# A change to a kernel

A Trainium2 kernel in raw Bass. Each change is traced through the code before it is run; then its result is given, and at the end why.

## The inputs

From the reference program:

~~~python
kernel_name = 'mk_gnn_preln_d4_gnn_r8_20fe96'
~~~

The reference program's inputs, by name, type and shape:

~~~text
x: float32 [6250, 128]
src: int32 [106250]
dst: int32 [106250]
L0_gnn_mlp_w1: float32 [256, 64]
L0_gnn_mlp_b1: float32 [64]
L0_gnn_mlp_w2: float32 [64, 1]
L0_gnn_mlp_b2: float32 [1]
L0_gnn_conv_w: float32 [128, 128]
L0_gnn_conv_b: float32 [128]
L1_gnn_W1: float32 [128, 256]
L1_gnn_b1: float32 [256]
L1_gnn_W2: float32 [256, 128]
L1_gnn_b2: float32 [128]
L2_gnn_Wm1: float32 [128, 256]
L2_gnn_bm1: float32 [256]
L2_gnn_Wm2: float32 [256, 128]
L2_gnn_bm2: float32 [128]
L2_gnn_Wn1: float32 [256, 256]
L2_gnn_bn1: float32 [256]
L2_gnn_Wn2: float32 [256, 128]
L2_gnn_bn2: float32 [128]
L3_gnn_W0: float32 [128, 128]
L3_gnn_b0: float32 [128]
L3_gnn_W1: float32 [128, 128]
L3_gnn_b1: float32 [128]
L3_gnn_W2: float32 [128, 128]
L3_gnn_b2: float32 [128]
~~~

## The kernel

This version passes the check below. Parts that the changes do not touch are left out, as marked.

~~~python
import concourse.bass as bass
from concourse import mybir
from contextlib import ExitStack
P = 128
N = 6250
E = 106250
D = 128
MH = 64
HID = 256
EPS = 1e-5
WIN_SHIFT = 7
NW = -(-N // P)
# ... lines 13 to 16 left out
T = -(-E // P)
TC = -(-T // P)
TPAD = TC * P
STEPS = T + NW - 1
S = 4
RING = 6
HELD = 8
SUMS = 4
LOW = 3
KEYS = 4
GROUPS = -(-STEPS // S)
KPAD = TPAD
FAR = 1 << 20
PARTS = 3
assert KPAD >= GROUPS * S and 1 << WIN_SHIFT == P
DB = -(-N // P)
SPARE = DB
BLOCKS = DB + 1
ROW_BITS, SRC_BITS = 13, 6
RUN = 2048
RUN_TILES = RUN // P
RUNS = -(-E // RUN)
SLOTS = RUNS - 1
RA = RUNS // S
COLS = RUNS * RUN_TILES
SCATTERS = COLS // S
EARLY = GROUPS * 2 // 3
DUMP = (1 << SRC_BITS) - 1
HALVES = ((0, 25), (25, DB))
# ... lines 46 to 53 stand in the diff
def pipeline(count, stages):
    for at in range(count + max(lag for lag, _ in stages)):
        for lag, stage in stages:
# ... lines 57 to 60 left out
        self.eng, self.sem, self.n = eng, sem, 0
# ... lines 62 to 66 left out
def build(nc, a, out):
    f32, i32, bf16, f16 = mybir.dt.float32, mybir.dt.int32, mybir.dt.bfloat16, mybir.dt.float16
    ALU, ACT, AX = mybir.AluOpType, mybir.ActivationFunctionType, mybir.AxisListType
    ENG = mybir.EngineType
    table = nc.dram_tensor("table", (NB * P, MH + D), f32, kind="Internal").ap()
    h_rows = nc.dram_tensor("h_rows", (GROUPS, P, S * D), f32, kind="Internal").ap()
    low_list = nc.dram_tensor("low_list", (KPAD, P), bf16, kind="Internal").ap()
    edge_list = [nc.dram_tensor(n, (TPAD, P), i32, kind="Internal").ap() for n in ("src_list", "dst_list")]
    key_list = nc.dram_tensor("key_list", (KPAD, P), f32, kind="Internal").ap()
    adj = nc.dram_tensor("adj", (BLOCKS * P << ROW_BITS, 1), f16, kind="Internal").ap()
    adj_rows = adj.rearrange("(w p r) o -> w p (r o)", p=P, r=1 << ROW_BITS)
    with ExitStack() as ctx, ExitStack() as early:
        def sb(name, shape, dt=f32, at=ctx):
            return at.enter_context(nc.sbuf_tensor(name, shape, dt))
        def sem(name):
            return ctx.enter_context(nc.semaphore(name))
        x = sb("x", [P, NB, D])
# ... lines 84 to 89 stand in the diff
        deg_ok = sb("deg_ok", [P, 2, NB])
        ident = sb("ident", [P, P])
        chunk = sb("chunk", [P, CB, D])
# ... lines 93 to 115 left out
        dst_mlp = sb("dst_mlp", [P, NB, PARTS, MH], bf16, early)
        key = sb("key", [P, KPAD], f32, early)
        key_row = sb("key_row", [P, KEYS, S, P], f32, early)
        chunk_of = sb("chunk_of", [P, KPAD], f32, early)
        chunk_iota = sb("chunk_iota", [P, PARTS, DB], f32, early)
        inv_parts = sb("inv_parts", [P, PARTS, DB], bf16, early)
# ... lines 122 to 124 left out
        keep = sb("keep", [P, 2, S], i32, early)
        dumped = sb("dumped", [P, 2, S], i32, early)
        dump = sb("dump", [P, S], i32, early)
        carry_p = sb("carry_p", [P, 1], f32, early)
        dump_f = sb("dump_f", [P, S], f32, early)
        pad = sb("pad", [P, 2], i32, early)
        first_weight = sb("first_weight", [P, P], f32, early)
        window_iota = sb("window_iota", [P, P], f32, early)
        window_iota_b = sb("window_iota_b", [P, P], bf16, early)
# ... lines 134 to 139 stand in the diff
        last_step = sb("last_step", [P, TC], f32, early)
        tile_iota = sb("tile_iota", [P, TC], f32, early)
        new_weight = sb("new_weight", [P, 2, S], f32, early)
        rest = sb("rest", [P, 2, S], f32, early)
        weight_parts = sb("weight_parts", [P, 2, S, PARTS + 1], bf16, early)
# ... lines 145 to 148 left out
        with ExitStack() as first:
            step_iota = sb("step_iota", [P, KPAD], f32, first)
            window_f = sb("window_f", [P, KPAD], f32, first)
            rows_n = sb("rows_n", [P, 2, TC, P], f32, first)
            src_nat = sb("src_nat", [P, KPAD], f32, first)
            dst_nat = sb("dst_nat", [P, KPAD], f32, first)
            changed = sb("changed", [P, KPAD], bf16, first)
            carried = sb("carried", [P, SLOTS * RUN_TILES], f32, first)
            spare_row = sb("spare_row", [P, SLOTS, RUN_TILES], f32, first)
            place_n = sb("place_n", [P, KPAD], i32, first)
        src_i, dst_i = (rows_n[:, e, :, :].rearrange("p c j -> p (c j)").bitcast(i32) for e in range(2))
        low_i = src_i.rearrange("p (c j) -> p c j", c=TC)
        low_b = rows_n[:, 1, :, :].rearrange("p c j -> p (c j)").bitcast(bf16)[:, 0:TC * P].rearrange("p (c j) -> p c j", c=TC)
        key_rows = src_nat[:, :].rearrange("p (c j) -> p c j", c=TC)
        with ExitStack() as turned:
# ... lines 164 to 167 left out
            inv_all = sb("inv_all", [P, S, PARTS, DB], f32, turned)
# ... lines 169 to 178 left out
        halves = sb("halves", [P, AR, HALF_C, P], f16)
        parts = [sb(f"parts{k}", [P, NB, PARTS, D], bf16) for k in range(2)]
        spare_parts = sb("spare_parts", [P, PARTS, D], bf16)
        summed_f = sb("summed_f", [P, D])
        source = sb("source", [P, 2, D])
# ... lines 184 to 192 left out
        rows_i = h.ap().rearrange("p b d -> p (b d)").bitcast(i32)[:, 0:2 * TC * P].rearrange(
            "p (e c j) -> p e c j", e=2, c=TC)
        reached = acc.ap().rearrange("p b d -> p (b d)")[:, 0:TC * KPAD].rearrange("p (c k) -> p c k", c=TC)
        rows_f = acc.ap().rearrange("p b d -> p (b d)")[:, 0:2 * TC * P].rearrange("p (e c j) -> p e c j", e=2, c=TC)
        ps = ctx.enter_context(nc.psum_tensor("ps", [P, 4096], f32))
        BANK = 512
        products = ps[:, 0:SUMS * BANK].rearrange("p (r s d) -> p r s d", r=SUMS, s=S)
        ps_onehot_t = ps[:, 0:2 * BANK].bitcast(bf16).rearrange("p (r n) -> p r n", r=2)[:, :, 0:S * P].rearrange(
            "p r (s e) -> p r s e", s=S)
        ps_mlp = ps[:, 4 * BANK:6 * BANK].rearrange("p (r s m) -> p r s m", r=2, m=MH)
        ps_deg = ps[:, 6 * BANK:6 * BANK + NW * (PARTS + 1)]
        ps_inv = ps[:, 4 * BANK:8 * BANK].rearrange("p (r h n) -> p r h n", r=2, h=2)[:, :, :, 0:S // 2 * PARTS * DB].rearrange(
            "p r h (s t c) -> p r h s t c", s=S // 2, t=PARTS)
        ps_t = ps[:, 0:CN]
        ps_out = ps[:, 2 * BANK:2 * BANK + CN].rearrange("p (b d) -> p b d", b=CB)
        ps_tile_halves = ps[:, 0:2 * BANK].rearrange("p (h k) -> p h k", h=2)[:, :, 0:KPAD // 2]
        ps_tile_t = ps[:, 2 * BANK:2 * BANK + TC]
        ps_edges = ps[:, 3 * BANK:3 * BANK + 2 * TC * P].rearrange("p (e k) -> p e k", e=2)
        ps_changes = ps[:, 3 * BANK:5 * BANK].rearrange("p (h k) -> p h k", h=2)[:, :, 0:KPAD // 2]
# ... lines 212 to 217 stand in the diff
        ps_up = ps[:, 4 * BANK:4 * BANK + 2 * D].rearrange("p (h d) -> p h d", h=2)
        ps_down = ps[:, 5 * BANK:5 * BANK + D]
        def signals(name):
# ... lines 221 to 235 left out
        GCN1 = dict(kind="gcn1", up=w_up["L1_gnn_W1"], up_b=b_col["L1_gnn_b1"], down=w_down["L1_gnn_W2"])
        MESSAGE = dict(kind="message", up=w_up["L2_gnn_Wm1"], up_b=b_col["L2_gnn_bm1"], down=w_down["L2_gnn_Wm2"])
        UPDATE = dict(kind="update", up=w_up2, up_b=b_col["L2_gnn_bn1"], down=w_down["L2_gnn_Wn2"])
# ... lines 239 to 241 left out
        LAYER = [GCN1, MESSAGE, UPDATE, GCN3A, GCN3B, GCN3C]
# ... lines 243 to 258 left out
        low_stored = sem("low_stored")
        inverses_split = sem("inverses_split")
# ... lines 261 to 266 stand in the diff
        nat_changes = sem("nat_changes")
        changed_set = sem("changed_set")
# ... lines 269 to 278 left out
        scattered = [sem(f"scattered{s}") for s in range(S)]
# ... lines 280 to 301 left out
        half_in = [sem(f"half_in{j}") for j in range(AR)]
        half_used = sem("half_used")
        merged = sem("merged")
        reduced = sem("reduced")
        spare_set = sem("spare_set")
# ... lines 307 to 313 left out
        tabled = sem("tabled")
# ... lines 315 to 323 left out
        def counted(p, g):
            first, many = (0, EARLY) if p == 0 else (EARLY, SCATTERS - EARLY)
            return range(first + many * g // GROUPS, first + many * (g + 1) // GROUPS)
# ... lines 327 to 331 left out
        def windows(g, engine):
            at = window_of[0:1, bass.ds(g * S, S)]
# ... lines 334 to 343 stand in the diff
        def _(sp):
            full = (TC - 1) * P
# ... lines 346 to 348 left out
            for e, name in enumerate(("src", "dst")):
                sp.dma_start(rows_i[:, e, 0:TC - 1, :],
                             a[name][0:full * P].rearrange("(c p j) -> p c j", p=P, j=P)).then_inc(rows_in, 16)
            sp.wait_ge(pads_set, 2)
            for e, name in enumerate(("src", "dst")):
                sp.dma_start(rows_i[0:rest_rows, e, TC - 1, :],
                             a[name][full * P:(full + rest_rows) * P].rearrange("(p j) -> p j", j=P)).then_inc(rows_in, 16)
                sp.dma_start(rows_i[rest_rows:rest_rows + 1, e, TC - 1, 0:E % P],
# ... lines 357 to 375 left out
            for g in range(GROUPS):
                rows_gathered(sp, g)
                sp.dma_start(h_rows[g].rearrange("p (s d) -> p s d", s=S), rows_0[:, g % RING, :, MH:MH + D]).then_inc(rows_kept[g % RING], 16)
                for n in counted(0, g + 3) if g + 3 < GROUPS else ():
                    load_keys(sp, n)
                if g % 4 == 0 and g // 4 < BLOCKS:
                    sp.dma_start(adj_rows[g // 4, :, 0:DB * P], zero16).then_inc(zeroed, 16)
                if g == 2:
                    sp.dma_start(adj_rows[0, :, DUMP * P:(DUMP + 1) * P], zero16[:, 0:P]).then_inc(zeroed, 16)
            for j in range(RING):
                sp.wait_ge(rows_kept[j], 16 * len(range(j, GROUPS, RING)))
            sp.wait_ge(inverses_split, 1)
            for g in range(GROUPS):
                after(sp, low_turned, g - LOW + 1)
                sp.dma_start(low_row[:, g % LOW, :], low_list[g * S:(g + 1) * S, :].rearrange("s e -> (s e)").partition_broadcast(P)
# ... lines 391 to 411 stand in the diff
                sp.wait_ge(out_set, b + 1)
                rows_here = min(P, N - b * P)
                sp.dma_start(out[b * P:b * P + rows_here, :], x[0:rows_here, b, :]).then_inc(out_stored, 16)
            sp.wait_ge(MLP["stored"], 32 * NC)
            sp.wait_ge(low_stored, 16)
# ... lines 417 to 419 left out
        def _(pool):
            nc.gpsimd.iota(step_iota[:, :], [[1, KPAD]], base=0, channel_multiplier=0,
                           allow_small_or_imprecise_dtypes=True).then_inc(iotas, 1)
            nc.gpsimd.iota(tile_iota[:, :], [[P, TC]], base=0, channel_multiplier=1,
# ... lines 424 to 426 left out
            nc.gpsimd.memset(ones[:, :], 1.0).then_inc(iotas, 1)
            pool.wait_ge(iotas, 4)
            nc.gpsimd.affine_select(out=ident[:, :], in_=ones[:, :], compare_op=ALU.is_equal, fill=0.0, base=0,
                                    pattern=[[-1, P]], channel_multiplier=1).then_inc(iotas, 1)
            nc.gpsimd.affine_select(out=upto[:, :], in_=ones[:, :], compare_op=ALU.is_ge, fill=0.0, base=0,
                                    pattern=[[1, P]], channel_multiplier=-1).then_inc(iotas, 1)
            nc.gpsimd.affine_select(out=first_weight[:, :], in_=ones[:, :], compare_op=ALU.is_ge, fill=512.0, base=0,
# ... lines 434 to 442 left out
            nc.gpsimd.iota(dump[:, :], [[1, S]], base=DUMP * P, channel_multiplier=1 << ROW_BITS).then_inc(iotas, 1)
# ... lines 444 to 463 left out
            def scatter(g):
                pool.wait_ge(deduped, g + 1)
                for s in range(S):
                    k = g * S + s
                    after(pool, scattered[s], 16 * g)
                    nc.gpsimd.indirect_dma_start(out=adj[:, :], out_offset=bass.IndirectOffsetOnAxis(ap=place[:, k:k + 1], axis=0),
                                                 in_=count16[:, k:k + 1], in_offset=None, compute_op=ALU.add).then_inc(scattered[s], 16)
            pool.wait_ge(MLP["stored"], 32 * NC)
            for g in range(GROUPS):
                gather(g)
            pool.wait_ge(zeroed, 16 * (BLOCKS + 1))
            for g in range(SCATTERS):
                scatter(g)
        @block.scalar
        def _(act):
            loads = [(w_mlp_cat[:, 0:MH], a["L0_gnn_mlp_w1"][0:D, :]), (w_mlp_cat[:, MH:2 * MH], a["L0_gnn_mlp_w1"][D:2 * D, :])]
            loads += [(w[:, :], a[n][:, :]) for n, w in list(w_conv.items()) + list(w_up.items())]
            loads += [(w[:, :, :], a[n].rearrange("(h p) d -> p h d", p=P)) for n, w in list(w_down.items()) + [("L2_gnn_Wn1", w_up2)]]
# ... lines 482 to 520 left out
            act.wait_ge(inverses, PARTS)
# ... lines 522 to 527 left out
            def take_root():
                roots[0] += 1
                act.wait_ge(d_var, roots[0])
                nc.scalar.activation(rstd_d[:, :], rstd_d[:, :], ACT.Sqrt).then_inc(d_root, 1)
            def copy_source(q, w):
                n = q * DB + w
                act.wait_ge(d_turned, n + 1)
                after(act, d_upped if "up" in LAYER[q] else d_multiplied, uppings(q) + w if "up" in LAYER[q] else n)
                if LAYER[q]["kind"] == "message":
                    nc.scalar.activation(source_t[:, 0, :], ps_turn[:, 0, :], ACT.Relu).then_inc(d_turned_sb, 1)
                elif LAYER[q]["kind"] == "update":
# ... lines 539 to 541 left out
            def relu_hidden(q, w):
                if "up" in LAYER[q]:
                    act.wait_ge(d_upped, uppings(q) + w + 1)
                    after(act, d_multiplied, q * DB + w)
                    for half in range(2):
                        last = nc.scalar.activation(hidden[:, half, :], ps_up[:, half, :], ACT.Relu,
                                                    bias=LAYER[q]["up_b"][:, half:half + 1])
                    last.then_inc(d_upped_sb, 1)
# ... lines 550 to 567 stand in the diff
            pe.wait_ge(iotas, 15)
            pe.wait_ge(reached_set, 1)
            for k0 in range(0, KPAD, KPAD // 2):
                for c in range(TC):
                    nc.tensor.matmul(ps_tile_halves[:, k0 // (KPAD // 2), :], ones[:, :], reached[:, c, k0:k0 + KPAD // 2],
                                     start=(c == 0), stop=(c == TC - 1))
            for k in range(TC):
                for c in range(TC):
# ... lines 576 to 581 stand in the diff
                    last = nc.tensor.transpose(ps_edges[:, e, c * P:(c + 1) * P], rows_n[:, e, c, :], ident[:, :])
            last.then_inc(nat_turned, 1)
            pe.wait_ge(nat_set, 1)
            ends = dst_nat[:, RUN_TILES - 1:RUN_TILES - 1 + RUN_TILES * SLOTS:RUN_TILES]
            for k in range(2):
                nc.tensor.matmul(ps_changes[:, k, :], shift[:, :], dst_nat[:, k * (KPAD // 2):(k + 1) * (KPAD // 2)], start=True, stop=True)
            nc.tensor.matmul(ps_carry_b, ident[:, P - 1:P].to_broadcast([P, P]), ends, start=True, stop=True)
            nc.tensor.matmul(ps_carry_p[0:SLOTS, :], ends, ident[:, P - 1:P], start=True, stop=True).then_inc(nat_changes, 1)
            pe.wait_ge(changed_set, 1)
            for k in range(2):
                last = nc.tensor.matmul(ps_runs[:, k, :], upto[:, :], changed[:, k * (KPAD // 2):(k + 1) * (KPAD // 2)], start=True, stop=True)
            last.then_inc(runs_counted, 1)
            pe.wait_ge(keys_set, 1)
            for c in range(TC):
# ... lines 596 to 650 left out
            def sum_rows(g):
                pe.wait_ge(onehots, GROUPS + g + 1)
# ... lines 653 to 665 left out
            pipeline(GROUPS, [(4, sum_degrees), (1, dst_half), (0, turn_onehots)])
            add_no_degrees(False)
            pe.wait_ge(inverses_split, 1)
            pipeline(GROUPS, [(0, spread_inverses), (2, sum_rows)])
# ... lines 670 to 699 stand in the diff
                    pe.wait_ge(sourced, (q - (q > LAYER.index(UPDATE))) * DB + w + 1)
                    nc.tensor.transpose(ps_turn[:, 0, :], source[:, 0, :], ident[:, :]).then_inc(d_turned, 1)
            def up(q, w):
                one = LAYER[q]
                if "up" in one:
                    pe.wait_ge(d_turned_sb, q * DB + w + 1)
                    after(pe, d_upped_sb, uppings(q) + w)
                    sources = 2 if one["kind"] == "update" else 1
                    for half in range(2):
                        for n in range(sources):
                            by = one["up"][:, n, half * P:(half + 1) * P] if sources > 1 else one["up"][:, half * P:(half + 1) * P]
                            last = nc.tensor.matmul(ps_up[:, half, :], by, source_t[:, n, :], start=(n == 0), stop=(n == sources - 1))
                    last.then_inc(d_upped, 1)
            def down(q, w):
                one = LAYER[q]
                after(pe, d_taken, q * DB + w)
                if "up" in one:
                    pe.wait_ge(d_upped_sb, uppings(q) + w + 1)
                    for half in range(2):
                        last = nc.tensor.matmul(ps_down, hidden[:, half, :], one["down"][:, half, :], start=(half == 0), stop=(half == 1))
                else:
                    pe.wait_ge(d_turned_sb, q * DB + w + 1)
                    last = nc.tensor.matmul(ps_down, source_t[:, 0, :], one["conv"][:, :], start=True, stop=True)
# ... lines 723 to 749 stand in the diff
        def _(dve):
            made = [0]
            def link(instruction):
                made[0] += 1
                instruction.then_inc(prep, 1)
                dve.wait_ge(prep, made[0])
            nc.vector.memset(rows_i[:, 0, TC - 1, :], 0).then_inc(pads_set, 1)
            nc.vector.memset(rows_i[:, 1, TC - 1, :], FAR).then_inc(pads_set, 1)
            nc.vector.memset(x[:, N // P:NB, :], 0.0).then_inc(x_pad_set, 1)
            nc.vector.memset(deg[:, :, :], 0.0)
            nc.vector.memset(key[:, COLS:KPAD], 0.0)
            nc.vector.memset(place[:, COLS:KPAD], 0)
            link(nc.vector.memset(weight_parts[:, :, :, :], 1.0))
            dve.wait_ge(rows_in, 16 * 6)
            nc.vector.tensor_copy(rows_n[:, :, :, :], rows_i[:, :, :, :]).then_inc(rows_n_set, 1)
            link(nc.vector.tensor_scalar(last_window_i[:, :], rows_i[:, 1, :, P - 1], WIN_SHIFT, None, ALU.arith_shift_right))
            link(nc.vector.tensor_copy(last_window[:, :], last_window_i[:, :]))
            dve.wait_ge(iotas, 15)
            link(nc.vector.scalar_tensor_tensor(last_step[:, :], last_window[:, :], float(NW - 1), tile_iota[:, :],
                                                ALU.min, ALU.add))
# ... lines 770 to 775 stand in the diff
                                         step_iota[:, :].rearrange("p (h k) -> p h k", h=2), ps_tile_halves, ALU.subtract))
            nc.vector.tensor_copy(window_of[:, :], window_f[:, :])
# ... lines 778 to 782 left out
                                    ALU.not_equal).then_inc(changed_set, 1)
            of_runs = dst_nat[:, RUN_TILES:COLS].rearrange("p (n t) -> p n t", t=RUN_TILES)
            in_runs = carried[:, :].rearrange("p (n t) -> p n t", t=RUN_TILES)
            nc.vector.tensor_copy(carry_p[0:SLOTS, :], ps_carry_p[0:SLOTS, :])
            nc.vector.tensor_tensor(in_runs, of_runs, ps_carry_b.unsqueeze(2).to_broadcast([P, SLOTS, RUN_TILES]), ALU.is_equal)
            link(nc.vector.tensor_tensor(spare_row[:, :, :], spare_row[:, :, :], of_runs, ALU.subtract))
            link(nc.vector.tensor_tensor(spare_row[:, :, :], spare_row[:, :, :], in_runs, ALU.mult))
            link(nc.vector.tensor_tensor(of_runs, of_runs, spare_row[:, :, :], ALU.add))
            nc.vector.tensor_copy(src_i[:, :], src_nat[:, :])
            link(nc.vector.tensor_copy(dst_i[:, :], dst_nat[:, :]))
            nc.vector.tensor_scalar(pad[:, :], dst_i[:, E // P:E // P + 2], 19, None, ALU.arith_shift_right)
            link(nc.vector.tensor_scalar(place_n[:, :], dst_i[:, :], DUMP * P, ROW_BITS, ALU.bitwise_and, ALU.logical_shift_left))
            link(nc.vector.scalar_tensor_tensor(dst_i[:, :], dst_i[:, :], P - 1, place_n[:, :], ALU.bitwise_and, ALU.bitwise_or))
            link(nc.vector.tensor_scalar(place_n[:, :], src_i[:, :], P - 1, ROW_BITS, ALU.bitwise_and, ALU.logical_shift_left))
            nc.vector.tensor_tensor(dst_i[:, :], dst_i[:, :], place_n[:, :], ALU.bitwise_or)
            link(nc.vector.tensor_scalar(src_i[:, :], src_i[:, :], DUMP * P, None, ALU.bitwise_and))
            def by_tile(t):
                return t[:, 0:COLS].rearrange("p (a i r) -> p a i r", i=S, r=RUN_TILES)
            def by_group(t):
                return t[:, 0:COLS].rearrange("p (a r i) -> p a i r", i=S, r=RUN_TILES)
            for half in range(0, RA, 7):
                last = nc.vector.tensor_tensor(by_group(place)[:, half:min(half + 7, RA)], by_tile(dst_i)[:, half:min(half + 7, RA)],
                                               by_tile(src_i)[:, half:min(half + 7, RA)], ALU.bitwise_or)
            link(last)
            for k in range(2):
                at = COLS - 1 - (1 - k) * S
# ... lines 809 to 816 left out
            dve.wait_ge(steps_in, 16 * 2 * TC)
# ... lines 818 to 822 left out
            nc.vector.scalar_tensor_tensor(local_dst[:, :], window_f[:, :], -float(P), ps_edges[:, 1, :],
                                           ALU.mult, ALU.add).then_inc(steps_set, 1)
# ... lines 825 to 835 left out
            def normalize(p, i, own, into):
# ... lines 837 to 846 left out
                nc.vector.tensor_scalar(rstd[:, :], moments[:, :, 1], EPS, None, ALU.add).then_inc(p["variances"], 1)
# ... lines 848 to 870 left out
            def mlp_post(i, own):
                after(dve, MLP["stored"], i * 32)
                nc.vector.tensor_tensor(src_mlp[:, :, :], ps_out[:, :, 0:MH], row(b_mlp1, MH), ALU.add).then_inc(MLP["written"], 1)
# ... lines 874 to 910 left out
            def add_halves(g):
# ... lines 912 to 914 left out
                nc.vector.tensor_tensor(pre[:, g % 2], ps_mlp[:, g % 2, 0:S, :], rows_0[:, g % RING, :, 0:MH], ALU.add).then_inc(e_pre, 1)
            def reduce_logits(g):
                dve.wait_ge(e_gelu, g + 1)
                nc.vector.tensor_tensor(scaled[:, g % 2], gelu[:, g % 2], w_mlp2[:, :].unsqueeze(1).to_broadcast([P, S, MH]),
                                        ALU.mult).then_inc(e_scaled, 1)
                dve.wait_ge(e_scaled, g + 1)
                after(dve, e_tanh, g - 1)
                nc.vector.tensor_reduce(logit[:, g % 2], scaled[:, g % 2], AX.X, ALU.add).then_inc(e_logit, 1)
            def write_weights(g):
                dve.wait_ge(e_tanh, g + 1)
                now, left, split = new_weight[:, g % 2], rest[:, g % 2], weight_parts[:, g % 2]
                nc.vector.tensor_scalar(now, tanh_half[:, g % 2], 0.5, 0.5, ALU.mult, ALU.add).then_inc(splitting, 1)
# ... lines 927 to 940 left out
            for part in range(1, PARTS):
                nc.vector.tensor_tensor(deg[:, :, 0], deg[:, :, 0], deg[:, :, part], ALU.add).then_inc(inverses, 1)
# ... lines 943 to 945 left out
            nc.vector.tensor_scalar(dinv[:, :, :], both, 1.0, 1e-30, ALU.add, ALU.max).then_inc(inverses, 1)
            dve.wait_ge(degree_roots, 1)
            nc.vector.reciprocal(dinv[:, :, :], dinv[:, :, :]).then_inc(inverses, 1)
            dve.wait_ge(inverses, PARTS + 1)
            nc.vector.tensor_tensor(dinv[:, :, :], dinv[:, :, :], deg_ok[:, :, :], ALU.mult).then_inc(inverses, 1)
            dve.wait_ge(inverses, PARTS + 2)
# ... lines 952 to 961 left out
            def pick(g):
# ... lines 963 to 971 left out
                nc.vector.tensor_tensor(norm[:, j, :], inv_src[:, j, :], weight[:, g * S:(g + 1) * S], ALU.mult).then_inc(picked, 1)
                dve.wait_ge(picked, g + 1)
            def weigh_and_add(g):
                behind = g - SUMS + 2
                if behind >= 0:
                    window = windows(behind, ENG.DVE)
                    dve.wait_ge(summed, GROUPS + behind + 1)
                if g < GROUPS:
                    after(dve, summed, GROUPS + g - SUMS + 1 if g >= SUMS else 0)
                for s in range(S):
                    if behind >= 0:
                        after(dve, added, behind * S + s)
                        to = acc[:, bass.ds(window[s], 1), :].rearrange("p o d -> p (o d)")
                        nc.vector.tensor_tensor(to, to, products[:, behind % SUMS, s, :], ALU.add).then_inc(added, 1)
# ... lines 986 to 1000 left out
            dve.wait_ge(added, GROUPS * S)
            dve.wait_ge(zeroed, 16 * (BLOCKS + 1))
# ... lines 1003 to 1005 left out
            def conv0_pre(i, own):
                after(dve, CONV0["turned"], i)
                nc.vector.tensor_tensor(chunk[:, :, :], some(acc, i), inverse(0, i), ALU.mult).then_inc(CONV0["fed"], 1)
# ... lines 1009 to 1031 left out
            def normalize_block(w, into):
                step(nc.vector.bn_stats(stats_d[:, :], x[:, w, :]))
                step(nc.vector.bn_aggr(moments_d[:, :], stats_d[:, :]))
                nc.vector.tensor_scalar(rstd_d[:, :], moments_d[:, 1:2], EPS, None, ALU.add).then_inc(d_var, 1)
                roots[0] += 1
# ... lines 1037 to 1064 stand in the diff
                    step(nc.vector.scalar_tensor_tensor(x[:, w, :], norm_d[:, :], 0.0, x[:, w, :], ALU.max, ALU.add))
                    normalize_block(w, source[:, 0, :]).then_inc(sourced, 1)
                    dve.wait_ge(sourced, DB + w + 1)
                    step(nc.vector.tensor_scalar(acc[:, w, :], source[:, 0, :], 0.0, None, ALU.max))
                else:
                    nc.vector.scalar_tensor_tensor(source[:, 0, :], summed_f[:, :], inv, acc[:, w, :], ALU.mult, ALU.add).then_inc(sourced, 1)
            def set_table(q, w):
                one = LAYER[q]
                kind = one["kind"]
                n = q * DB + w
                dve.wait_ge(d_multiplied, n + 1)
                inv = dinv[:, 1, w:w + 1]
                def taken(instruction):
                    instruction.then_inc(d_taken, 1)
                    dve.wait_ge(d_taken, n + 1)
                if kind == "gcn1":
                    taken(nc.vector.tensor_scalar(table_d[:, :], ps_down, inv, None, ALU.mult))
                elif kind == "message":
                    taken(nc.vector.tensor_tensor(table_d[:, :], ps_down, b_row["L2_gnn_bm2"][:, :], ALU.add))
                elif kind == "update":
                    taken(nc.vector.tensor_tensor(x[:, w, :], x[:, w, :], ps_down, ALU.add))
                    step(nc.vector.tensor_tensor(x[:, w, :], x[:, w, :], b_row["L2_gnn_bn2"][:, :], ALU.add))
                    step(nc.vector.tensor_tensor(x[:, w, :], x[:, w, :], acc[:, w, :], ALU.add))
                    step(normalize_block(w, norm_d[:, :]))
                    step(nc.vector.tensor_scalar(table_d[:, :], norm_d[:, :], 0.0, inv, ALU.max, ALU.mult))
                elif kind == "gcn3":
                    taken(nc.vector.tensor_tensor(norm_d[:, :], ps_down, one["b"][:, :], ALU.add))
                    step(nc.vector.tensor_scalar(table_d[:, :], norm_d[:, :], 0.0, inv, ALU.max, ALU.mult))
                else:
                    taken(nc.vector.tensor_tensor(x[:, w, :], x[:, w, :], ps_down, ALU.add))
                    nc.vector.tensor_tensor(x[:, w, :], x[:, w, :], one["b"][:, :], ALU.add).then_inc(out_set, 1)
                    return
# ... lines 1097 to 1112 stand in the diff
    import concourse.bacc as bacc
    from concourse.bass_utils import run_bass_kernel_spmd as run
    nc = bacc.Bacc("TRN2", target_bir_lowering=False, num_devices=1)
    arrays = {name: np.ascontiguousarray(v) for name, v in inputs.items()}
    aps = {name: nc.dram_tensor(f"in_{name}", v.shape, mybir.dt.from_np(v.dtype), kind="ExternalInput").ap()
           for name, v in arrays.items()}
    out = nc.dram_tensor("out", (N, D), mybir.dt.float32, kind="ExternalOutput").ap()
# ... lines 1120 to 1122 left out
~~~

## The check

Each version is built for the chip and then run in the instruction-level simulator with its race detector on. The run must end, and the outputs must be finite and agree with the reference within bounds. A version can fail by a data race, a semaphore race, a deadlock, NaN or inf, wrong values, a read of memory that it has not written, or a refusal by the build. The simulator fills memory that was never written with NaN and refuses most reads of bytes that still belong to an earlier tile.

## Change 1, to the kernel above

~~~diff
--- before.py
+++ after.py
@@ -46,8 +46,13 @@
 HALF_C = 25
 AR = 5
 LAYERS = 6
+SETS = ((0, 36), (36, DB))
+UNITS = [(0, w) for w0, w1 in SETS for w in [SPARE, *range(w0, w1)]]
+UNITS += [(q, w) for q in range(1, LAYERS) for w in [SPARE, *range(DB)]]
+FIRST = {q: UNITS.index((q, SPARE)) for q in range(LAYERS)}
+BATCH_SHIFT = 6
 SEGS = ((0, 17), (17, 34), (34, DB))
-assert RUNS % S == 0 and SLOTS <= P and DB <= DUMP and GROUPS * S <= KPAD and COLS <= KPAD
+assert 1 << BATCH_SHIFT == S * RUN_TILES and RUNS % S == 0 and SLOTS <= P and DB <= DUMP and GROUPS * S <= KPAD and COLS <= KPAD
 def after(eng, sem, value):
     if value > 0:
         eng.wait_ge(sem, value)
@@ -84,6 +89,7 @@
         acc = sb("acc", [P, NB, D])
         slot_of = sb("slot_of", [P, DB, P], bf16)
         place = sb("place", [P, KPAD], i32)
+        needed = sb("needed", [P, 1], i32)
         count16 = sb("count16", [P, KPAD], f16)
         deg = sb("deg", [P, NB, PARTS + 1])
         dinv = sb("dinv", [P, 2, NB])
@@ -134,6 +140,7 @@
         ident_b = sb("ident_b", [P, P], bf16, early)
         ones = sb("ones", [P, P], f32, early)
         shift = sb("shift", [P, P], f32, early)
+        in_first = sb("in_first", [P, TC + 1], f32, early)
         upto = sb("upto", [P, P], bf16, early)
         last_window_i = sb("last_window_i", [P, TC], i32, early)
         last_window = sb("last_window", [P, TC], f32, early)
@@ -212,6 +219,7 @@
         ps_runs = ps[:, 5 * BANK:7 * BANK].rearrange("p (h k) -> p h k", h=2)[:, :, 0:KPAD // 2]
         ps_keys = ps[:, 3 * BANK:3 * BANK + KPAD]
         ps_carry_b = ps[:, 7 * BANK:7 * BANK + SLOTS]
+        ps_needed = ps[:, 7 * BANK + P + 1:7 * BANK + P + 2]
         ps_carry_p = ps[:, 7 * BANK + P:7 * BANK + P + 1]
         ps_sum = [ps[:, k * BANK:k * BANK + PARTS * D] for k in range(3)]
         ps_turn = ps[:, 3 * BANK:3 * BANK + 2 * D].rearrange("p (n d) -> p n d", n=2)
@@ -261,6 +269,9 @@
         passed = sem("passed")
         inverses = sem("inverses")
         degree_roots = sem("degree_roots")
+        in_first_set = sem("in_first_set")
+        needed_counted = sem("needed_counted")
+        needed_set = sem("needed_set")
         rows_n_set = sem("rows_n_set")
         nat_turned = sem("nat_turned")
         nat_set = sem("nat_set")
@@ -334,10 +345,14 @@
             return nc.values_load_multi_w_load_instructions(
                 at, engines=[engine], min_val=0, max_val=NW - 1,
                 skip_runtime_bounds_check_because="a step's window is at most the last one, as the merge path has it")[1]
-        def position(q, k):
-            return q * BLOCKS + k
-        def half_number(q, k, half):
-            return 2 * position(q, 0) + (2 * half + k if k < 2 else 2 * k + half)
+        def half_number(u, half):
+            q, w = UNITS[u]
+            k = u - FIRST[q]
+            return 2 * FIRST[q] + 2 * half + k if q > 0 and k < 2 else 2 * u + half
+        def spares(u):
+            return sum(w == SPARE for _, w in UNITS[:u + 1])
+        def block_of(u):
+            return UNITS[u] if 0 <= u < len(UNITS) and UNITS[u][1] != SPARE else None
         def uppings(q):
             return sum(DB for one in LAYER[:q] if "up" in one)
         @block.sync
@@ -391,21 +406,24 @@
                              ).then_inc(low_in[g % LOW], 16)
                 after(sp, summed, GROUPS + g - RING + 1 if g >= RING else 0)
                 sp.dma_start(rows[:, g % RING, :, :].rearrange("p s d -> p (s d)"), h_rows[g]).then_inc(rows_back[g % RING], 16)
-            for s in range(S):
-                sp.wait_ge(scattered[s], 16 * SCATTERS)
             sp.wait_ge(added, GROUPS * S)
-            for n in range(LAYERS * BLOCKS * 2):
-                q, k = n // (2 * BLOCKS), n % (2 * BLOCKS) // 2
-                half = n % 2
-                if k < 2:
-                    k, half = half, k
-                w = SPARE if k == 0 else k - 1
+            halves_in = sorted((half_number(u, half), u, half) for u in range(len(UNITS)) for half in range(2))
+            for n, u, half in halves_in:
+                q, w = UNITS[u]
+                if q == 0 and w == SPARE and half == 0 and u > 0:
+                    for s in range(S):
+                        sp.wait_ge(scattered[s], 16 * SCATTERS)
+                elif u == 0 and half == 0:
+                    sp.wait_ge(needed_set, 1)
+                    at_least = sp.value_load(needed[0:1, 0:1], min_val=16 * RUN_TILES, max_val=16 * SCATTERS)
+                    for s in range(S):
+                        sp.wait_ge(scattered[s], at_least)
                 c0, c1 = HALVES[half]
                 after(sp, half_used, n - AR + 1)
                 sp.dma_start(halves[:, n % AR, 0:c1 - c0, :].rearrange("p c j -> p (c j)"),
                              adj_rows[w, :, c0 * P:c1 * P]).then_inc(half_in[n % AR], 16)
-                if q == LAYERS - 1 and half == 1 and k >= 6:
-                    b = k - 6
+                if q == LAYERS - 1 and half == 1 and 5 <= w < DB:
+                    b = w - 5
                     sp.wait_ge(out_set, b + 1)
                     sp.dma_start(out[b * P:(b + 1) * P, :], x[:, b, :]).then_inc(out_stored, 16)
             for b in range(BLOCKS - 6, DB):
@@ -550,18 +568,14 @@
             def behind(q, w):
                 copy_source(q, w)
                 relu_hidden(q, w)
-            for q in range(LAYERS):
-                for k in range(BLOCKS):
-                    if k == 0 and q > 0:
-                        behind(q - 1, DB - 1)
-                        if LAYER[q - 1]["kind"] == "update":
-                            take_root()
-                    elif k > 1:
-                        behind(q, k - 2)
-                    if k > 0 and LAYER[q]["kind"] == "message":
+            for u in range(len(UNITS)):
+                before = block_of(u - 1)
+                if before:
+                    behind(*before)
+                    if LAYER[before[0]]["kind"] == "update":
                         take_root()
-                    if k > 1 and LAYER[q]["kind"] == "update":
-                        take_root()
+                if block_of(u) and LAYER[UNITS[u][0]]["kind"] == "message":
+                    take_root()
             behind(LAYERS - 1, DB - 1)
         @block.tensor
         def _(pe):
@@ -576,6 +590,8 @@
                     last = nc.tensor.matmul(ps_tile_t[:, k:k + 1], reached[:, c, k * P:(k + 1) * P], ones[:, 0:1],
                                             start=(c == 0), stop=(c == TC - 1))
             last.then_inc(tiles_counted, 1)
+            pe.wait_ge(in_first_set, 1)
+            nc.tensor.matmul(ps_needed, ones[:, :], in_first[:, TC:TC + 1], start=True, stop=True).then_inc(needed_counted, 1)
             pe.wait_ge(rows_n_set, 1)
             for e in range(2):
                 for c in range(TC):
@@ -670,30 +686,30 @@
             pe.wait_ge(added, GROUPS * S)
             dense(CONV0)
             pe.wait_ge(CONV0["written"], NC)
-            def add_sources(q, k, c0, c1):
-                s = position(q, k)
+            def add_sources(u, c0, c1):
+                q, w = UNITS[u]
                 for c in range(c0, c1):
-                    n = half_number(q, k, int(c >= HALF_C))
+                    n = half_number(u, int(c >= HALF_C))
                     if c in (0, HALF_C):
                         pe.wait_ge(half_in[n % AR], 16 * (n // AR + 1))
                     if c == 0:
-                        after(pe, reduced, s - 2)
-                    if k == 0 and c == DB - 2:
+                        after(pe, reduced, u - 2)
+                    if w == SPARE and c == DB - 2:
                         after(pe, tabled, q * DB - 1)
-                    last = nc.tensor.matmul(ps_sum[s % 3], halves[:, n % AR, c - HALF_C * (c >= HALF_C), :],
+                    last = nc.tensor.matmul(ps_sum[u % 3], halves[:, n % AR, c - HALF_C * (c >= HALF_C), :],
                                             parts[q % 2][:, c, :, :].rearrange("p t d -> p (t d)"),
-                                            start=(c == 0), stop=(k == 0 and c == DB - 1))
+                                            start=(c == 0), stop=(w == SPARE and c == DB - 1))
                     if c in (HALF_C - 1, DB - 1):
                         last.then_inc(half_used, 1)
-            def add_spare(q, k):
-                pe.wait_ge(spare_set, q + 1)
-                nc.tensor.matmul(ps_sum[position(q, k) % 3], slot_of[:, k - 1, :], spare_parts[:, :, :].rearrange("p t d -> p (t d)"),
+            def add_spare(u):
+                pe.wait_ge(spare_set, spares(u))
+                nc.tensor.matmul(ps_sum[u % 3], slot_of[:, UNITS[u][1], :], spare_parts[:, :, :].rearrange("p t d -> p (t d)"),
                                  start=False, stop=True).then_inc(merged, 1)
             def turn_source(q, w):
                 n = q * DB + w
                 after(pe, d_turned_sb, n)
                 if LAYER[q]["kind"] == "update":
-                    pe.wait_ge(reduced, position(q, w + 1) + 1)
+                    pe.wait_ge(reduced, UNITS.index((q, w)) + 1)
                     nc.tensor.transpose(ps_turn[:, 0, :], acc[:, w, :], ident[:, :])
                     nc.tensor.transpose(ps_turn[:, 1, :], source[:, 1, :], ident[:, :]).then_inc(d_turned, 1)
                 else:
@@ -723,27 +739,27 @@
                 last.then_inc(d_multiplied, 1)
             def behind(q, w, stage):
                 (turn_source, up, down)[stage](q, w)
-            for q in range(LAYERS):
-                for k in range(BLOCKS):
-                    one = (q, k - 2) if k > 1 else (q - 1, DB - 1) if k == 0 and q > 0 else None
-                    older = (q, k - 3) if k > 2 else (q - 1, DB - 2 + k) if k < 2 and q > 0 else None
-                    for third, (c0, c1) in enumerate(SEGS):
-                        add_sources(q, k, c0, c1 if k > 0 else min(c1, DB - 1))
-                        if older and third == 0 and LAYER[older[0]]["kind"] == "message":
-                            down(*older)
-                        if one:
-                            late = LAYER[one[0]]["kind"] == "message"
-                            if third == late:
-                                turn_source(*one)
-                            if third == 1 + late:
-                                up(*one)
-                            if third == 2 and not late:
-                                down(*one)
-                        if k == 1 and third == 1:
-                            after(pe, tabled, q * DB)
-                            add_sources(q, 0, DB - 1, DB)
-                    if k > 0:
-                        add_spare(q, k)
+            for u in range(len(UNITS)):
+                q, w = UNITS[u]
+                split_spare = q > 0 and w == SPARE
+                one, older = block_of(u - 1), block_of(u - 2)
+                for third, (c0, c1) in enumerate(SEGS):
+                    add_sources(u, c0, min(c1, DB - 1) if split_spare else c1)
+                    if older and third == 0 and LAYER[older[0]]["kind"] == "message":
+                        down(*older)
+                    if one:
+                        late = LAYER[one[0]]["kind"] == "message"
+                        if third == late:
+                            turn_source(*one)
+                        if third == 1 + late:
+                            up(*one)
+                        if third == 2 and not late:
+                            down(*one)
+                    if q > 0 and u == FIRST[q] + 1 and third == 1:
+                        pe.wait_ge(tabled, q * DB)
+                        add_sources(FIRST[q], DB - 1, DB)
+                if w != SPARE:
+                    add_spare(u)
             turn_source(LAYERS - 1, DB - 1)
             down(LAYERS - 1, DB - 1)
         @block.vector
@@ -770,6 +786,13 @@
             for c in range(TC):
                 last = nc.vector.tensor_scalar(reached[:, c, :], step_iota[:, :], last_step[:, c:c + 1], None, ALU.is_gt)
             last.then_inc(reached_set, 1)
+            link(nc.vector.tensor_scalar(in_first[:, 0:TC], last_window[:, :], float(SETS[0][1]), None, ALU.is_lt))
+            nc.vector.tensor_reduce(in_first[:, TC:TC + 1], in_first[:, 0:TC], AX.X, ALU.add).then_inc(in_first_set, 1)
+            dve.wait_ge(needed_counted, 1)
+            link(nc.vector.tensor_copy(needed[:, :], ps_needed))
+            link(nc.vector.tensor_scalar(needed[:, :], needed[:, :], BATCH_SHIFT, None, ALU.arith_shift_right))
+            link(nc.vector.tensor_scalar(needed[:, :], needed[:, :], float(16 * RUN_TILES), float(16 * RUN_TILES), ALU.mult, ALU.add))
+            nc.vector.tensor_scalar(needed[:, :], needed[:, :], 16 * SCATTERS, None, ALU.min).then_inc(needed_set, 1)
             dve.wait_ge(tiles_counted, 1)
             nc.vector.tensor_copy(tile_of[:, :], ps_tile_t).then_inc(tile_of_set, 1)
             link(nc.vector.tensor_tensor(window_f[:, :].rearrange("p (h k) -> p h k", h=2),
@@ -1037,28 +1060,28 @@
                 dve.wait_ge(d_root, roots[0])
                 step(nc.vector.reciprocal(rstd_d[:, :], rstd_d[:, :]))
                 return nc.vector.tensor_scalar(into, x[:, w, :], moments_d[:, 0:1], rstd_d[:, 0:1], ALU.subtract, ALU.mult)
-            def reduce_sum(q, k, into):
-                s = position(q, k)
-                nc.vector.tensor_reduce(into, ps_sum[s % 3].rearrange("p (t d) -> p d t", t=PARTS), AX.X, ALU.add).then_inc(reduced, 1)
-                dve.wait_ge(reduced, s + 1)
+            def reduce_sum(u, into):
+                nc.vector.tensor_reduce(into, ps_sum[u % 3].rearrange("p (t d) -> p d t", t=PARTS), AX.X, ALU.add).then_inc(reduced, 1)
+                dve.wait_ge(reduced, u + 1)
             def split(table, to, signal):
                 step(nc.vector.tensor_copy(to[:, 0, :], table))
                 step(nc.vector.tensor_tensor(left_d[:, :], table, to[:, 0, :], ALU.subtract))
                 step(nc.vector.tensor_copy(to[:, 1, :], left_d[:, :]))
                 nc.vector.tensor_tensor(to[:, 2, :], left_d[:, :], to[:, 1, :], ALU.subtract).then_inc(signal, 1)
-            def take_spare(q):
-                dve.wait_ge(half_used, 2 * position(q, 0) + 3)
-                reduce_sum(q, 0, summed_f[:, :])
+            def take_spare(u):
+                dve.wait_ge(half_used, half_number(u, 1) + 1)
+                reduce_sum(u, summed_f[:, :])
                 split(summed_f[:, :], spare_parts, spare_set)
-            def take_sums(q, w):
+            def take_sums(u):
+                q, w = UNITS[u]
                 kind = LAYER[q]["kind"]
                 dve.wait_ge(merged, q * DB + w + 1)
                 after(dve, d_turned, q * DB + w)
                 inv = dinv[:, 1, w:w + 1]
                 if kind == "update":
-                    reduce_sum(q, w + 1, source[:, 1, :])
+                    reduce_sum(u, source[:, 1, :])
                     return
-                reduce_sum(q, w + 1, summed_f[:, :])
+                reduce_sum(u, summed_f[:, :])
                 if kind == "message":
                     step(nc.vector.scalar_tensor_tensor(norm_d[:, :], summed_f[:, :], inv, acc[:, w, :], ALU.mult, ALU.add))
                     step(nc.vector.tensor_tensor(norm_d[:, :], norm_d[:, :], b_row["L1_gnn_b2"][:, :], ALU.add))
@@ -1097,16 +1120,16 @@
                 if kind != "message":
                     step(nc.vector.tensor_scalar(acc[:, w, :], table_d[:, :], inv, None, ALU.mult))
                 split(table_d[:, :], parts[(q + 1) % 2][:, w], tabled)
-            for q in range(LAYERS):
-                for k in range(BLOCKS):
-                    if k == 0:
-                        if q > 0:
-                            set_table(q - 1, DB - 1)
-                        take_spare(q)
-                    else:
-                        take_sums(q, k - 1)
-                    if k > 1:
-                        set_table(q, k - 2)
+            for u in range(len(UNITS)):
+                before = block_of(u - 1)
+                if block_of(u):
+                    take_sums(u)
+                    if before:
+                        set_table(*before)
+                else:
+                    if before:
+                        set_table(*before)
+                    take_spare(u)
             set_table(LAYERS - 1, DB - 1)
 def kernel(**inputs):
     import numpy as np
~~~

### Trace

1. The diff, hunk by hunk.
- Constants: `SETS`, `UNITS`, `FIRST` and `BATCH_SHIFT`. Layer 0 becomes two sets, each led by its own SPARE unit.
- `needed` is [P,1] i32 and `in_first` is [P,8] f32. `ps_needed` is bank 7, column 129.
- New semaphores are `in_first_set`, `needed_counted` and `needed_set`.
- `half_number`, `spares` and `block_of` replace `position`.
- SP: the wait for all scatters moves from before the half loads to unit 37. Unit 0 gets a register-valued wait instead.
- ACT, PE and DVE loops run over `UNITS`. PE adds one matmul, and DVE adds the calculation of `needed`.

2. Sizes. DB=49, T=831, TC=7, KPAD=896, COLS=832, SCATTERS=208, GROUPS=220. SETS is (0,36),(36,49). Unit 0 is (0,SPARE), units 1 to 36 are windows 0 to 35, unit 37 is (0,SPARE), and units 38 to 50 are windows 36 to 48. FIRST[1]=51, and there are 301 units in all.

3. Do the new preparation instructions have ordered inputs? `last_window` was finished by a `link`. `in_first[:, 0:TC]` is linked before the reduce, and the reduce increments `in_first_set`. PE waits for that, multiplies by `ones`, and increments `needed_counted`. DVE waits for it before reading PSUM. The next bank 7 writes, `ps_carry_b` and `ps_carry_p`, follow `pe.wait_ge(nat_set, 1)`. `nat_set` depends on the natural-order conversion, whose instruction is in left-out lines. The printed DVE order puts the `needed` reads before the run calculations. Every read of `needed` is separated from its write by `link`, and SP waits for `needed_set`. DVE waits for `needed_counted` before `tiles_counted`, but PE needs only `in_first_set` there, so no cycle forms.

4. Is the value right? Let n be the number of tiles whose last window is below 36. Tile n can still contain such an edge. One batch is 64 tiles in 16 scatter groups, as `by_tile` and `by_group` show. The required count is therefore ((n>>6)+1)*16 groups, times 16 per semaphore, which is (n>>6)*256+256. The code forms that and caps it at 3328. For n near 610, 9*256+256=2560, which is 160 groups. FAR padding gives window 8192 and is not counted. Values stay far below 2^24, so the fp32 arithmetic is exact. The count holds.

5. Can different increments meet the register wait? `after(pool, scattered[s], 16 * g)` stands before each increment of `scattered[s]`. Each semaphore therefore has one outstanding scatter, and reaching 2560 means groups 0 to 159 landed. No ambiguity is found.

6. Half numbers. In layer 0 unit u uses 2u and 2u+1. Unit 37 uses 74 and 75, and `take_spare(37)` waits for 76. In layer 1, FIRST=51: spare halves are 102 and 104, and the next unit's are 103 and 105. PE finishes spare half 0, block half 0, spare half 1, then block half 1, in that order. `take_spare(51)` waits for 105 completions, so number 104 is complete. `sorted` makes SP load in the same order.

7. Can the second spare overwrite `spare_parts` too early? DVE first executes `take_sums(36)`, which waits `merged` at 36, so `add_spare(36)` has ended. Then `take_spare(37)` splits, and `add_spare(38)` waits `spares(38)`=2. Layer 1 waits for 3. The old `q + 1` counts are shifted consistently.

8. PSUM reuse. Unit u uses `ps_sum[u % 3]` after `reduced` reaches u-2, which covers unit u-3. At unit 37, PE runs the dense stages for (0,35). DVE's `set_table(0,35)` waits `d_multiplied` at 36, which that unit supplies. Unit 38 requires `reduced` at 36, and unit 36 has already made it 37. The message `down` at a layer start still receives DB-2 and then DB-1. ACT takes the same roots in the same order. The output copies use w=5 gives b=0 through w=48 gives b=43, with the tail from 44. No deadlock appears.

9. The removed wait also covered buffer reuse. `halves` is placed after the early stack. `place` and `count16` belong to `ctx`, so late scatters do not read released memory. The late duplicate work on DVE uses early buffers, but SP still waits `added` at 880. Whether its last instruction precedes the last add lies in left-out lines, so nothing is concluded there.

10. Which DRAM bytes are still being changed when halves load? `place` is (destination block << 20) | (source low << 13) | source block*128 | destination low. For windows 0 to 35, the cutoff in step 4 covers every real write. Dump entries start at column 63*128=8064, while half loads stop at 49*128=6272. Those block reads are disjoint from later scatters.

11. Does the same hold for block 49, the SPARE one? An edge whose destination equals the last destination of the previous run is moved to block 49, with its run slot as low bits. Groups 160 to 207 in the example handle tiles 640 to 831, runs 40 to 51. A destination has about 17 edges on average, so nearly all these run boundaries carry one. Their scatters write block 49 at columns c*128+slot, for slots near 39 to 50.

12. At unit 0, SP waits only `at_least` = 2560, then issues `adj_rows[SPARE, :, 0:3200]`, and next columns 3200 to 6271. Each run covers all 128 low positions of every source block, including slots 39 to 50. Does anything order groups 160 to 207 against those reads? Pool waits only `deduped` and its own `scattered`. SP's all-scatters wait comes at n=74, after unit 0's loads. `added` does not imply a scatter completed. Nothing printed closes it. The Trainium skill's DMA page says DMAs are ordered only by waiting for the completion semaphore, and that an accumulate reads its destination and writes it later.

13. Would this change values? `slot_of` for windows 0 to 35 should select only slots belonging to those windows, and the partial later counts are finite. Unit 37 rereads the block after all scatters. The result is likely correct despite the overlap, but the two accesses still touch the same DRAM bytes without order. The passing code allows four simultaneous scatters. Runs and per-lane dump addresses make their actual elements disjoint, so that passing behaviour fits a detector working from real addresses. It does not settle whether indirect destinations are tracked.

14. Weighing: counts, PSUM and semaphore numbering hold. The one unclosed access is the first SPARE load against the late scatter-adds, forecast to be reported as a data race. The remaining doubt is the detector's treatment of indirect DRAM writes.

Verdict before the run: it fails with a data race (chance of passing: 42 in 100).

### Result

The version failed with a data race.

~~~text
RaceCondition: Single-core race (core 0)
READ(adj) without proper synchronization with prior op WRITE(adj) that updates scattered0 to 2576, but this READ only waited on scattered0 >= 2560. Both are SDMA packets (numbered per (queue, engine) ring, over the whole run, in the order their producers registered them): prior is packet #1534 on SWDGE queue 0 (qPoolDynamic) engine 0; current is packets on HWDGE queue of SP (qSPDynamicHW) engines 0,1,2,3,4,5,6,7,8,9,10,11,12,13,14,15 (#889 on engine 0): different DMA queues, and nothing but a waited semaphore orders packets across queues. Remedy: wait the earlier DMA's semaphore before issuing [cut]
Prior Instruction I-8937 :  PL DMACopy out=[dt.float16@adj_set:[[1, 52428800], [1, 1]]] in=[dt.float16@count16_set+640:[[896, 128], [1, 1]], dt.int32@place_set+640:[[896, 128], [1, 1]], R[Pool_last_index_8935]] queue=qPoolDynamic mode=Copy oob_is_err=True cce_op=AluOpType.add single_packet=False ant_dge_precooked=False  update:S[scattered0]+=16
Current Instruction I-1773 :  SP DMACopy wait:S[scattered3]>=R[SP_tmp_load_needed_1760] out=[dt.float16@halves_set:[[16000, 128], [1, 3200]]] in=[dt.float16@adj_set+51380224:[[8192, 128], [1, 3200]]] queue=qSPDynamicHW mode=Copy oob_is_err=True cce_op=AluOpType.bypass single_packet=False ant_dge_precooked=True  update:S[half_in0]+=16
~~~

## Trying a fix

Step 12 found this: offset 51380224 is 49*2^20, the SPARE block, and unit 0's load of 3200 columns waits only for 2560, while group 160 raises `scattered0` to 2576. Early and late runs need disjoint columns there, keeping the early start.

~~~diff
--- before.py
+++ after.py
@@ -52,6 +52,7 @@
 FIRST = {q: UNITS.index((q, SPARE)) for q in range(LAYERS)}
 BATCH_SHIFT = 6
+FRONT = P // 2
 SEGS = ((0, 17), (17, 34), (34, DB))
-assert 1 << BATCH_SHIFT == S * RUN_TILES and RUNS % S == 0 and SLOTS <= P and DB <= DUMP and GROUPS * S <= KPAD and COLS <= KPAD
+assert 1 << BATCH_SHIFT == S * RUN_TILES and RUNS % S == 0 and SLOTS <= FRONT and DB <= DUMP and GROUPS * S <= KPAD and COLS <= KPAD
 def after(eng, sem, value):
     if value > 0:
@@ -421,6 +422,11 @@
                 c0, c1 = HALVES[half]
                 after(sp, half_used, n - AR + 1)
-                sp.dma_start(halves[:, n % AR, 0:c1 - c0, :].rearrange("p c j -> p (c j)"),
-                             adj_rows[w, :, c0 * P:c1 * P]).then_inc(half_in[n % AR], 16)
+                half_to, half_of = halves[:, n % AR, 0:c1 - c0, :], adj_rows[w, :, c0 * P:c1 * P]
+                if u == 0:
+                    half_to = halves[:, n % AR, 0:c1 - c0, 0:FRONT]
+                    half_of = half_of.rearrange("p (c j) -> p c j", j=P)[:, :, 0:FRONT]
+                else:
+                    half_to = half_to.rearrange("p c j -> p (c j)")
+                sp.dma_start(half_to, half_of).then_inc(half_in[n % AR], 16)
                 if q == LAYERS - 1 and half == 1 and 5 <= w < DB:
                     b = w - 5
@@ -697,7 +703,10 @@
                     if w == SPARE and c == DB - 2:
                         after(pe, tabled, q * DB - 1)
-                    last = nc.tensor.matmul(ps_sum[u % 3], halves[:, n % AR, c - HALF_C * (c >= HALF_C), :],
-                                            parts[q % 2][:, c, :, :].rearrange("p t d -> p (t d)"),
-                                            start=(c == 0), stop=(w == SPARE and c == DB - 1))
+                    spans = [(0, P)] if w != SPARE else [(0, FRONT)] if u == 0 else [(0, FRONT), (FRONT, P)]
+                    for j0, j1 in spans:
+                        last = nc.tensor.matmul(ps_sum[u % 3][0:j1 - j0, :], halves[:, n % AR, c - HALF_C * (c >= HALF_C), j0:j1],
+                                                parts[q % 2][:, c, :, :].rearrange("p t d -> p (t d)"),
+                                                start=(c == 0 and j0 == 0),
+                                                stop=(w == SPARE and c == DB - 1 and (j0, j1) == spans[-1]))
                     if c in (HALF_C - 1, DB - 1):
                         last.then_inc(half_used, 1)
@@ -807,4 +816,8 @@
             of_runs = dst_nat[:, RUN_TILES:COLS].rearrange("p (n t) -> p n t", t=RUN_TILES)
             in_runs = carried[:, :].rearrange("p (n t) -> p n t", t=RUN_TILES)
+            dve.wait_ge(needed_set, 1)
+            link(nc.vector.tensor_scalar(in_first[:, TC:TC + 1], needed[:, :], S / (16 * RUN_TILES), float(SPARE * P - 1), ALU.mult, ALU.add))
+            link(nc.vector.tensor_scalar(in_runs, spare_row[:, :, :], in_first[:, TC:TC + 1], float(FRONT), ALU.is_ge, ALU.mult))
+            link(nc.vector.tensor_tensor(spare_row[:, :, :], spare_row[:, :, :], in_runs, ALU.add))
             nc.vector.tensor_copy(carry_p[0:SLOTS, :], ps_carry_p[0:SLOTS, :])
             nc.vector.tensor_tensor(in_runs, of_runs, ps_carry_b.unsqueeze(2).to_broadcast([P, SLOTS, RUN_TILES]), ALU.is_equal)
@@ -1062,15 +1075,18 @@
                 return nc.vector.tensor_scalar(into, x[:, w, :], moments_d[:, 0:1], rstd_d[:, 0:1], ALU.subtract, ALU.mult)
             def reduce_sum(u, into):
-                nc.vector.tensor_reduce(into, ps_sum[u % 3].rearrange("p (t d) -> p d t", t=PARTS), AX.X, ALU.add).then_inc(reduced, 1)
+                nc.vector.tensor_reduce(into, ps_sum[u % 3][0:into.shape[0], :].rearrange("p (t d) -> p d t", t=PARTS), AX.X, ALU.add).then_inc(reduced, 1)
                 dve.wait_ge(reduced, u + 1)
             def split(table, to, signal):
+                left = left_d[0:table.shape[0], :]
                 step(nc.vector.tensor_copy(to[:, 0, :], table))
-                step(nc.vector.tensor_tensor(left_d[:, :], table, to[:, 0, :], ALU.subtract))
-                step(nc.vector.tensor_copy(to[:, 1, :], left_d[:, :]))
-                nc.vector.tensor_tensor(to[:, 2, :], left_d[:, :], to[:, 1, :], ALU.subtract).then_inc(signal, 1)
+                step(nc.vector.tensor_tensor(left, table, to[:, 0, :], ALU.subtract))
+                step(nc.vector.tensor_copy(to[:, 1, :], left))
+                nc.vector.tensor_tensor(to[:, 2, :], left, to[:, 1, :], ALU.subtract).then_inc(signal, 1)
             def take_spare(u):
                 dve.wait_ge(half_used, half_number(u, 1) + 1)
-                reduce_sum(u, summed_f[:, :])
-                split(summed_f[:, :], spare_parts, spare_set)
+                reduce_sum(u, summed_f[0:FRONT, :])
+                if u == 0:
+                    step(nc.vector.memset(spare_parts[FRONT:P, :, :], 0.0))
+                split(summed_f[0:FRONT, :], spare_parts[0:FRONT, :, :], spare_set)
             def take_sums(u):
                 q, w = UNITS[u]
~~~

Runs from 40 on now write slots 103 to 114, while unit 0 reads only slots 0 to 63, so its bytes are final at 2560. Later spare units add both slot ranges into PSUM rows 0 to 63, matching `slot_of`. The risks are a detector that takes strided reads as whole ranges, the initial `spare_row` values, which likely are 6272 plus the slot, and a hidden reuse race on `halves`. The address arithmetic favours a pass. Chance of passing: 66 in 100.

The patched version passed the check.

The pass confirms that no reported race remains and that the values agree; the patched version was not run on a chip. The patch cures the fault: late carried edges and unit 0's load use different bytes of block 49, and the early wait stays. Later spare units now take two matmuls per chunk. The slot threshold rests on the left-out fill of `spare_row`, as the forecast said. No run tested any hunk alone.

## Why change 1 failed

The deciding rule is the DMA page's: DMAs on different queues are ordered only by waiting for a completion semaphore. A partial count covers only the scatter-adds it counts, so a byte read on that count alone must not be written by a scatter-add outside the count, unless that write is ordered after the read. Before the change, SP waited for all four `scattered` semaphores at `16 * SCATTERS` before any load of `adj`, which covered the spare block as well as the windows.

On a chip, the values are likely unharmed. Late edges touch only late slots, windows below 36 should ignore those, and unit 37 rereads the block. The `slot_of` contents are left out and no chip run is shown, so this is not settled.

The trace in hindsight. The forecast was right. Steps 11 and 12 decided it, and the message bears them out. The result settles the doubt in steps 13 and 14: the detector does track these scatter writes to `adj` and reports them against the load. The pass of the patched version, whose late scatters still run beside the early load of the same block, fits step 13's reading that the detector works from real addresses. Step 13's view that the failing version's values are likely correct rests on `slot_of`, whose filling is left out, and was not tested. Step 3 on `nat_set` and step 9 on the last early-buffer use also rested on left-out lines; the patched version keeps both orders and no race was reported there.

To carry over. When a wait for all DMA writes is weakened to a partial count, check every region that is read before the remaining writes are waited for, above all a shared spill block that the later writes also reach.
